# A change to a kernel

A Trainium2 kernel in raw Bass. Each change is traced through the code before it is run; then its result is given, and at the end why.

## The inputs

From the reference program:

~~~python
kernel_name = 'mk_decoder_postln_d1_seqx_r4_93de76'
~~~

The reference program's inputs, by name, type and shape:

~~~text
x: float32 [8, 256, 512]
ctx_2048: float32 [8, 256, 512]
L0_attn_Wq: float32 [512, 512]
L0_attn_Wk: float32 [512, 512]
L0_attn_Wv: float32 [512, 512]
L0_attn_Wo: float32 [512, 512]
L0_attn_Wdown: float32 [32, 32]
L0_attn_Wup: float32 [32, 32]
L0_xattn_decay: float32 [1, 16, 1]
L0_ffn_gate_cp: float32 [8134]
L0_ffn_up_cp: float32 [8134]
L0_ffn_down_cp: float32 [8134]
~~~

## The kernel

This version passes the check below. Parts that the changes do not touch are left out, as marked.

~~~python
import numpy as np
import concourse.bass as bass
from concourse import mybir
from contextlib import ExitStack
F32 = mybir.dt.float32
F32R = mybir.dt.float32r
U8 = mybir.dt.uint8
I32 = mybir.dt.int32
ALU = mybir.AluOpType
ACT = mybir.ActivationFunctionType
AX = mybir.AxisListType
P = 128
B, T, D = 8, 256, 512
H, DH = 16, 32
NTOK = B * T
TT = T // P
KT = D // P
MT = H * DH // P
HG = P // DH
INTER = 2048
EPS = 1e-5
NS = INTER * D
NC = max(16, int(NS / 128.9))
ROWS = NS // D
RT = ROWS // P
CELLS = D // P
WIN = 9
WIDE = 14
DRIFT = WIDE - WIN + 1
TGRP = 4
PAD = 8
TAPS = 6
CHUNK = 256
NCHUNK = INTER // CHUNK
JT = CHUNK // P
NB = NTOK // 512
def spline_tables():
# ... lines 38 to 41 left out
    I = (s0 * num) // den
# ... lines 43 to 46 left out
    L = I[:, 0]
# ... lines 48 to 72 left out
    U = np.zeros((P, CELLS, 2, P))
# ... lines 74 to 81 left out
TILESTEP = 4 * P * D * (NC - 1) // (NS - 1) // 4
GRPBASE = [(g * TGRP * P * D * (NC - 1)) // (NS - 1) for g in range(RT // TGRP)]
def attend(dve, sem, value):
    if not (isinstance(value, int) and value <= 0):
        dve.wait_ge(sem, value)
def build(nc, x_d, ctx_d, wq_d, wk_d, wv_d, wo_d, wdown_d, wup_d, decay_d, gate_d, up_d, down_d,
          coef_d, sel_d, u_d, mask_d, out_d):
    top = ExitStack()
    def sem(name):
        return top.enter_context(nc.semaphore(name))
    def sb(stack, name, shape, dt=F32):
        return stack.enter_context(nc.sbuf_tensor(name, shape, dt))
# ... lines 94 to 96 left out
    cps_d = nc.dram_tensor("padded_control_points", [3, PAD + NC + PAD], F32).ap()
    x2_d = nc.dram_tensor("x2", [P, NTOK // P, D], F32).ap()
    with top:
        bank = [top.enter_context(nc.psum_tensor(f"bank{i}", [P, 512], F32)) for i in range(8)]
        ident = sb(top, "ident", [P, P])
# ... lines 102 to 111 left out
        ffn(nc, sem, sb, bank, ident, half, splD, powers, mask_d, x2_d, out_v)
def setup(nc, sem, sb, bank, ident, splD, powers, half, wgt, cps_d,
          wq_d, wk_d, wv_d, wo_d, wdown_d, wup_d, gate_d, up_d, down_d, coef_d, sel_d, u_d):
    tmp = ExitStack()
# ... lines 116 to 128 left out
    dst = [sb(tmp, f"spline_coef_rows_{n}", [P, RT, P]) for n in range(3)]
# ... lines 130 to 137 left out
    with nc.Block() as block:
        def copy_coef(copy, i, eng):
            n, g = divmod(i, 4)
            src = bank[6 + i % 2][:]
            if n < 2:
                o = splD[n][:, g * 512:(g + 1) * 512]
            else:
                o = splD[n][:].rearrange("p (q o) -> p o q", q=4)[:, g * P:(g + 1) * P, :]
                src = src.rearrange("p (o q) -> p o q", q=4)
            copy(o, src).then_inc(s_dTc[i % 2], 1)
        @block.sync
        def _(sp):
            for n, (src) in enumerate((gate_d, up_d, down_d)):
                sp.dma_start(cps_d[n:n + 1, PAD:PAD + NC], src.rearrange("(a n) -> a n", a=1)).then_inc(s_pad, 16)
                for at, c in ((0, 0), (PAD + NC, NC - 1)):
                    end = bass.AP(src.tensor, c, [[0, 1], [0, PAD], [1, 1]])
                    sp.dma_start(cps_d[n:n + 1, at:at + PAD].rearrange("a (n c) -> a n c", c=1), end).then_inc(s_pad, 16)
            for n, src in zip("qk", (wq_d, wk_d)):
                sp.dma_start(raw[n][:], src.rearrange("(m p) d -> p m d", p=P)).then_inc(s_raw[n], 16)
            sp.dma_start(sel_words[:], sel_d).then_inc(s_coef, 16)
            sp.dma_start(coef[:], coef_d).then_inc(s_coef, 16)
            sp.wait_ge(s_pad, 9 * 16)
            for n in range(3):
                for g in range(RT // TGRP):
                    src = bass.AP(cps_d.tensor, n * (PAD + NC + PAD) + PAD + GRPBASE[g] - 2 - (DRIFT - 1) + 1,
                                  [[4, P], [TILESTEP, TGRP], [1, WIDE]])
                    sp.dma_start(wide[:, n, g * TGRP:(g + 1) * TGRP, :], src).then_inc(s_wide, 16)
        @block.gpsimd
        def _(pool):
            nc.gpsimd.memset(ident[:], 0.0).then_inc(s_ident0, 1)
            for i, v in enumerate((EPS, 1e-36, -0.5)):
                nc.gpsimd.memset(half[:, i, :], v)
            pool.wait_ge(s_ident0, 1)
            nc.gpsimd.affine_select(out=ident[:], in_=ident[:], compare_op=ALU.not_equal, fill=1.0,
                                    base=0, pattern=[[-1, P]], channel_multiplier=1).then_inc(s_ident, 1)
        @block.scalar
        def _(act):
            act.wait_ge(s_zero, 2)
            for src, dst_ in ((wdown_d, diag_down), (wup_d, diag_up)):
                for g in range(HG):
                    act.dma_start(dst_[g * DH:(g + 1) * DH, g * DH:(g + 1) * DH], src).then_inc(s_diag, 16)
            for n, src in zip("vo", (wv_d, wo_d)):
                act.dma_start(raw[n][:], src.rearrange("(m p) d -> p m d", p=P)).then_inc(s_raw[n], 16)
            act.dma_start(u_f[:], u_d).then_inc(s_u, 16)
            for i in range(16):
                if i >= 12:
                    act.wait_ge(s_woT, i - 11)
                    nc.scalar.copy(woT[:, i - 12, :], bank[4 + i % 2][:]).then_inc(s_woTc, 1)
            for i in range(16):
                act.wait_ge(s_fold, i + 1)
                n = "qkvo"[i // 4]
                if n == "q":
                    nc.scalar.mul(wgt[n][0][:, i % 4, :], bank[i % 4][:], float(DH) ** -0.5).then_inc(s_hi, 1)
                else:
                    nc.scalar.copy(wgt[n][0][:, i % 4, :], bank[i % 4][:]).then_inc(s_hi, 1)
            for i in range(0, 12, 2):
                act.wait_ge(s_dT, i + 1)
                copy_coef(nc.scalar.copy, i, act)
        @block.tensor
        def _(pe):
            pe.wait_ge(s_ident, 1)
            pe.wait_ge(s_raw["o"], 16)
            for m in range(MT):
                if m >= 2:
                    pe.wait_ge(s_woTc, m - 1)
                for k in range(KT):
                    last = nc.tensor.transpose(bank[4 + m % 2][:, k * P:(k + 1) * P], raw["o"][:, k, m * P:(m + 1) * P], ident[:])
                last.then_inc(s_woT, 1)
            pe.wait_ge(s_diag, 2 * HG * 16)
            for i in range(12):
                n, k = "qkv"[i // 4], i % 4
                if k == 0:
                    pe.wait_ge(s_raw[n], 16)
                if i >= 4:
                    pe.wait_ge(s_lo, i - 3)
                for m in range(MT):
                    last = nc.tensor.matmul(bank[k][:, m * P:(m + 1) * P], raw[n][:, m, k * P:(k + 1) * P],
                                            diag_down[:], start=True, stop=True)
                last.then_inc(s_fold, 1)
            pe.wait_ge(s_woTc, MT)
            pe.wait_ge(s_upT, 1)
            for m in range(MT):
                pe.wait_ge(s_lo, 12 + m - 3)
                nc.tensor.matmul(bank[m][:], diag_upT[:], woT[:, m, :], start=True, stop=True).then_inc(s_fold, 1)
            for i in range(12):
                n, g = divmod(i, 4)
                pe.wait_ge(s_dlo, n + 1)
                if i >= 2:
                    pe.wait_ge(s_dTc[i % 2], i // 2)
                for k in range(4):
                    last = nc.tensor.transpose(bank[6 + i % 2][:, k * P:(k + 1) * P], dst[n][:, 4 * g + k, :], ident[:])
                last.then_inc(s_dT, 1)
        @block.vector
        def _(dve):
            nc.vector.memset(diag_down[:], 0.0).then_inc(s_zero, 1)
            nc.vector.memset(diag_up[:], 0.0).then_inc(s_zero, 1)
            dve.wait_ge(s_diag, 2 * HG * 16)
            nc.vector.transpose(diag_upT[:], diag_up[:]).then_inc(s_upT, 1)
            dve.wait_ge(s_u, 16)
            nc.vector.tensor_copy(powers[:], u_f[:])
            for i in range(16):
                dve.wait_ge(s_hi, i + 1)
                n = "qkvo"[i // 4]
                hi, lo = wgt[n]
                nc.vector.scalar_tensor_tensor(lo[:, i % 4, :], bank[i % 4][:], float(DH) ** -0.5 if n == "q" else 1.0,
                                               hi[:, i % 4, :].bitcast(F32), ALU.mult, ALU.subtract).then_inc(s_lo, 1)
            dve.wait_ge(s_coef, 32)
            dve.wait_ge(s_wide, 12 * 16)
            for n in range(3):
                src = wide[:, n, :, :]
                nc.vector.tensor_copy(win[:, n, :, :], src[:, :, DRIFT - 1:DRIFT - 1 + WIN]).then_inc(s_win, 1)
                for d in range(1, DRIFT):
                    dve.wait_ge(s_win, n * DRIFT + d)
                    m = sel[:, d, :].rearrange("p (t o) -> p t o", o=1).to_broadcast([P, RT, WIN])
                    nc.vector.copy_predicated(win[:, n, :, :], m, src[:, :, DRIFT - 1 - d:DRIFT - 1 - d + WIN]).then_inc(s_win, 1)
            for n in range(3):
                dve.wait_ge(s_win, (n + 1) * DRIFT)
                for k in range(TAPS):
                    o = dsum[:, n, :, :] if k == 0 else dmul[:, k % 2, :, :]
                    w = win[:, n, :, k:k + CELLS].rearrange("p t (c o) -> p t c o", o=1).to_broadcast([P, RT, CELLS, 8])
                    if k >= 3:
                        dve.wait_ge(s_add, n * (TAPS - 1) + k - 2)
                    elif n:
                        dve.wait_ge(s_add, n * (TAPS - 1))
                    nc.vector.tensor_tensor(o.rearrange("p t (c e) -> p t c e", e=8),
                                            w, coef[:, k, :, :].rearrange("p t (c e) -> p t c e", e=8), ALU.mult).then_inc(s_mul, 1)
                    if k:
                        dve.wait_ge(s_mul, n * TAPS + k + 1)
                        if k > 1:
                            dve.wait_ge(s_add, n * (TAPS - 1) + k - 1)
                        nc.vector.tensor_tensor(dsum[:, n, :, :], dsum[:, n, :, :], o, ALU.add).then_inc(s_add, 1)
                dve.wait_ge(s_add, (n + 1) * (TAPS - 1))
                src = dsum[:, n, :, :].rearrange("p t (c o e) -> p (t c) o e", o=1, e=4).to_broadcast([P, RT * 8, 2, 4])
                o = dst[n][:].rearrange("p t (c r e) -> p (t c) r e", r=4, e=4)
                nc.vector.tensor_copy(o[:, :, 0:2, :].bitcast(F32R), src).then_inc(s_dhi, 1)
                dve.wait_ge(s_dhi, n + 1)
                nc.vector.tensor_tensor(o[:, :, 2:4, :].bitcast(F32R), src, o[:, :, 0:2, :], ALU.subtract).then_inc(s_dlo, 1)
            for i in range(1, 12, 2):
                dve.wait_ge(s_dT, i + 1)
                copy_coef(nc.vector.tensor_copy, i, dve)
    tmp.close()
def attention(nc, sem, sb, bank, ident, const, wgt, x_v, ctx_v, decay_d, x2_d):
    S, PJ, MI = bank[0:4], bank[4:7], bank[7]
    xin = sb("xin", [P, TT, D])
    xres = sb("xres", [P, TT, D])
    xT = sb("xT_hi", [P, KT, T], F32R), sb("xT_lo", [P, KT, T], F32R)
    stage = sb("qk_hi", [P, 2, T], F32R), sb("qk_lo", [P, 2, T], F32R)
    stack = sb("qk_stack", [P, MT, HG, 2, T], F32R)
    V = sb("V", [P, TT, D])
    probs = sb("probs", [P, HG, TT, T])
    probsT = sb("probsT", [P, HG, TT, T])
    nmax = sb("minus_max", [P, HG, TT])
    rsum = sb("row_sum", [P, TT, HG])
    rinv = sb("row_sum_inverse", [P, TT, P])
    Rb = sb("inverse_by_query", [P, T])
    y = sb("heads_out", [P, T])
    yT = sb("yT_hi", [P, MT, T], F32R), sb("yT_lo", [P, MT, T], F32R)
    cin = sb("ctx_in", [P, TT, D])
    csq = sb("ctx_squared_T", [P, KT, T])
    rsT = sb("recurrence_T", [P, KT, T])
    rs1 = sb("recurrence_plus_one", [P, TT, D])
    r1 = sb("residual", [P, TT, D])
    x2s = sb("x2_out", [P, TT, D])
    dec = sb("decay", [P, KT])
    st6 = sb("bn_stats", [P, 2, TT, 6])
    mv = sb("mean_var", [P, 2, TT, 2])
    ve = sb("var_eps", [P, 2, TT])
    rstd = sb("rstd", [P, 2, TT])
    behind = sb("behind", [P, 1])
    size, size1, scl, mu, q1, q2, keep, rkeep, e1, e2, e3 = (
        sb(n, [P, TT]) for n in "size size_one scale scaled_size q1 q2 keep rstd_kept eps1 eps2 eps3".split())
    names = ("xin xres ctx dec "
             "xt q k v s t r y ct rs o "
             "xh qh kh vc exp pta ra yh csq rs1 "
             "xl max ql kl ptv yv yl rinv scan r1 bn1 mv1 x1 t2 bn2 mv2 x2 "
             "size size1 scl ts keep rkeep "
             "ve1 rstd1 e1 e2 e3 ve2 rstd2 x2st").split()
    s = {n: sem(f"a_{n}") for n in names}
    s_stk = [sem(f"a_stack{m}") for m in range(MT)]
    NSTK = 24 * 16
    def inc(ins, name, by=1):
        ins.then_inc(s[name], by)
    def wait(eng, name, value):
        attend(eng, s[name], value)
    def pe_xt(pe, nb):
        wait(pe, "xin", 16 * nb + 16)
        for kp in range(2):
            wait(pe, "ptv", 8 * (nb - 1))
            wait(pe, "xl", 2 * nb - 2 + kp + 1)
            for k2 in range(2):
                for t in range(TT):
                    k = 2 * kp + k2
                    last = nc.tensor.transpose(S[2 + kp][:, k2 * T + t * P:k2 * T + (t + 1) * P],
                                               xin[:, t, k * P:(k + 1) * P], ident[:])
            inc(last, "xt")
    def three(pe, out, w, x, first, last):
        (wh, wl), (xh, xl) = w, x
        nc.tensor.matmul(out, wh, xh, start=first, stop=False)
        nc.tensor.matmul(out, wh, xl, start=False, stop=False)
        return nc.tensor.matmul(out, wl, xh, start=False, stop=last)
    def pe_qk(pe, nb, m):
        if m == 0:
            wait(pe, "xh", 2 * nb + 2)
            wait(pe, "xl", 2 * nb + 2)
            wait(pe, "r1", 2 * (nb - 1))
        for i, (n, low) in enumerate((("q", "ql"), ("k", "kl"))):
            wait(pe, low, 4 * nb + m)
            for k in range(KT):
                last = three(pe, PJ[i][:, 0:T], [w[:, k, m * P:(m + 1) * P] for w in wgt[n]],
                             [x[:, k, :] for x in xT], k == 0, k == KT - 1)
            inc(last, n)
    def pe_v(pe, nb):
        for t in range(TT):
            wait(pe, "ql" if t == 0 else "kl", 4 * nb + 4)
            for k in range(KT):
                last = three(pe, PJ[t][:], [x[:, k, t * P:(t + 1) * P] for x in xT],
                             [w[:, k, :] for w in wgt["v"]], k == 0, k == KT - 1)
            inc(last, "v")
    def pe_s(pe, b, m):
        pe.wait_ge(s_stk[m], NSTK * b + NSTK)
        if m == 0:
            wait(pe, "rs1", 2 * b)
            wait(pe, "xh", 2 * b + 4) if not isinstance(b, int) or b < B - 1 else None
            wait(pe, "xl", 2 * b + 4) if not isinstance(b, int) or b < B - 1 else None
        for g in range(HG):
            wait(pe, "pta" if g < 2 else "ptv", 8 * b + 2 * m)
            for t in range(TT):
                last = nc.tensor.matmul(S[g][:, t * T:(t + 1) * T], stack[:, m, g, 0, t * P:(t + 1) * P],
                                        stack[:, m, g, 1, :], start=True, stop=True)
            inc(last, "s")
    def pe_t(pe, b, m):
        for g in range(HG):
            wait(pe, "exp", 32 * b + 8 * m + 2 * g + 2)
            for kt in range(TT):
                for t in range(TT):
                    last = nc.tensor.transpose(S[g][:, kt * T + t * P:kt * T + (t + 1) * P],
                                               probs[:, g, t, kt * P:(kt + 1) * P], ident[:])
            inc(last, "t")
        wait(pe, "rinv", 4 * b + m + 1)
        wait(pe, "yv", 4 * b + m)
        for t in range(TT):
            last = nc.tensor.transpose(MI[:, T + t * P:T + (t + 1) * P], rinv[:, t, :], ident[:])
        inc(last, "r")
    def pe_pv(pe, b, m):
        wait(pe, "ra", 4 * b + m + 1)
        if m == 0:
            wait(pe, "vc", 2 * b + 2)
        for kt in range(TT):
            for g in range(HG):
                if kt == 0:
                    wait(pe, "pta" if g < 2 else "ptv", 8 * b + 2 * m + g % 2 + 1)
                h = HG * m + g
                last = nc.tensor.matmul(MI[g * DH:(g + 1) * DH, 0:T], V[:, kt, h * DH:(h + 1) * DH],
                                        probsT[:, g, kt, :], start=kt == 0, stop=kt == TT - 1)
        inc(last, "y")
    def pe_ct(pe, b, kp):
        if kp == 0:
            wait(pe, "ctx", 16 * b + 16)
        wait(pe, "csq", 2 * b + kp)
        for k2 in range(2):
            for t in range(TT):
                k = 2 * kp + k2
                last = nc.tensor.transpose(PJ[2][:, k2 * T + t * P:k2 * T + (t + 1) * P],
                                           cin[:, t, k * P:(k + 1) * P], ident[:])
        inc(last, "ct")
    def pe_rs(pe, b):
        wait(pe, "scan", 4 * b + 4)
        wait(pe, "pta", 8 * b + 8)
        for t in range(TT):
            for k in range(KT):
                last = nc.tensor.transpose(S[t][:, k * P:(k + 1) * P], rsT[:, k, t * P:(t + 1) * P], ident[:])
            inc(last, "rs")
    def pe_o(pe, b, last_batch):
        wait(pe, "yh", 4 * b + 4)
        wait(pe, "yl", 4 * b + 4)
        for t in range(TT):
            if not last_batch:
                wait(pe, "vc", 2 * b + 2 + t + 1)
            for m in range(MT):
                last = three(pe, PJ[t][:], [v[:, m, t * P:(t + 1) * P] for v in yT],
                             [w[:, m, :] for w in wgt["o"]], m == 0, m == MT - 1)
            inc(last, "o")
    def pe_batch(pe, b, proj=True, xt=True):
        for m in range(MT):
            pe_s(pe, b, m)
            if m < 2:
                pe_ct(pe, b, m)
            if proj:
                pe_qk(pe, b + 1, m)
            pe_t(pe, b, m)
            pe_pv(pe, b, m)
        pe_rs(pe, b)
        if proj:
            pe_v(pe, b + 1)
        if xt:
            pe_xt(pe, b + 2)
        pe_o(pe, b, not proj)
    def act_xh(act, nb):
        for kp in range(2):
            wait(act, "xt", 2 * nb + kp + 1)
            if kp == 0:
                wait(act, "v", 2 * nb)
            inc(nc.scalar.copy(xT[0][:, 2 * kp:2 * kp + 2, :], S[2 + kp][:].rearrange("p (k t) -> p k t", k=2)), "xh")
    def act_qkh(act, nb, m):
        for i, n in enumerate("qk"):
            wait(act, n, 4 * nb + m + 1)
            if i == 0:
                if m:
                    act.wait_ge(s_stk[m - 1], NSTK * nb + NSTK)
                else:
                    attend(act, s_stk[MT - 1], NSTK * nb)
            inc(nc.scalar.copy(stage[0][:, i, :], PJ[i][:, 0:T]), n + "h")
    def act_v(act, nb):
        for t in range(TT):
            wait(act, "v", 2 * nb + t + 1)
            wait(act, "y", 4 * nb)
            inc(nc.scalar.copy(V[:, t, :], PJ[t][:]), "vc")
    def act_exp(act, b, m):
        for g in range(HG):
            wait(act, "max", 16 * b + 4 * m + g + 1)
            for t in range(TT):
                inc(nc.scalar.activation(probs[:, g, t, :], S[g][:, t * T:(t + 1) * T], ACT.Exp,
                                         bias=nmax[:, g, t:t + 1], accum_out=rsum[:, t, g:g + 1]), "exp")
    def act_yh(act, b, m):
        wait(act, "yv", 4 * b + m + 1)
        if m == 0:
            wait(act, "o", 2 * b)
        inc(nc.scalar.copy(yT[0][:, m, :], y[:]), "yh")
    def act_batch(act, b, proj=True, xt=True):
        for m in range(MT):
            act_exp(act, b, m)
            if m:
                act_yh(act, b, m - 1)
            if m < 2:
                wait(act, "ct", 2 * b + m + 1)
                wait(act, "scan", 4 * b)
                inc(nc.scalar.activation(csq[:, 2 * m:2 * m + 2, :], PJ[2][:].rearrange("p (k t) -> p k t", k=2),
                                         ACT.Square), "csq")
            if proj:
                act_qkh(act, b + 1, m)
            for g in range(2):
                wait(act, "t", 16 * b + 4 * m + g + 1)
                inc(nc.scalar.copy(probsT[:, g, :, :], S[g][:].rearrange("p (k t) -> p k t", k=2)), "pta")
            wait(act, "r", 4 * b + m + 1)
            inc(nc.scalar.copy(Rb[:], MI[:, T:2 * T]), "ra")
        act_yh(act, b, MT - 1)
        for t in range(TT):
            wait(act, "rs", 2 * b + t + 1)
            wait(act, "t2", 2 * b)
            inc(nc.scalar.activation(rs1[:, t, :], S[t][:], ACT.Copy, bias=1.0), "rs1")
        if proj:
            act_v(act, b + 1)
        if xt:
            act_xh(act, b + 2)
    def dve_xl(dve, nb):
        for kp in range(2):
            wait(dve, "xh", 2 * nb + kp + 1)
            inc(nc.vector.tensor_tensor(xT[1][:, 2 * kp:2 * kp + 2, :], S[2 + kp][:].rearrange("p (k t) -> p k t", k=2),
                                        xT[0][:, 2 * kp:2 * kp + 2, :].bitcast(F32), ALU.subtract), "xl")
    def dve_qkl(dve, nb, m):
        for i, n in enumerate("qk"):
            wait(dve, n + "h", 4 * nb + m + 1)
            inc(nc.vector.tensor_tensor(stage[1][:, i, :], PJ[i][:, 0:T], stage[0][:, i, :].bitcast(F32),
                                        ALU.subtract), n + "l")
    def dve_y(dve, b, m):
        wait(dve, "y", 4 * b + m + 1)
        wait(dve, "ra", 4 * b + m + 1)
        wait(dve, "yl", 4 * b + m)
        inc(nc.vector.tensor_tensor(y[:], MI[:, 0:T], Rb[:], ALU.mult), "yv")
    def dve_yl(dve, b, m):
        wait(dve, "yh", 4 * b + m + 1)
        inc(nc.vector.tensor_tensor(yT[1][:, m, :], y[:], yT[0][:, m, :].bitcast(F32), ALU.subtract), "yl")
    def norm_stats(dve, b, i, ready):
        for t in range(TT):
            wait(dve, ready, 2 * b + t + 1)
            inc(nc.vector.bn_stats(st6[:, i, t, :], r1[:, t, :]), f"bn{i + 1}")
        wait(dve, f"x{i + 1}", 2 * b)
        wait(dve, f"bn{i + 1}", 2 * b + 2)
        nc.vector.memset(behind[:], 0.0)
        for t in range(TT):
            inc(nc.vector.bn_aggr(mv[:, i, t, :], st6[:, i, t, :]), f"mv{i + 1}")
    def norm_apply(dve, b, i, out, inverse):
        for t in range(TT):
            inc(nc.vector.tensor_scalar(out[:, t, :], r1[:, t, :], mv[:, i, t, 0:1], inverse[:, t:t + 1],
                                        ALU.subtract, ALU.mult), f"x{i + 1}")
    def dve_norms(dve, b, part):
        if part == 0:
            norm_stats(dve, b, 0, "r1")
        elif part == 1:
            wait(dve, "rstd1", b + 1)
            norm_apply(dve, b, 0, r1, rstd[:, 0, :])
            wait(dve, "rs1", 2 * b + 2)
            for t in range(TT):
                wait(dve, "x1", 2 * b + t + 1)
                inc(nc.vector.tensor_tensor(r1[:, t, :], r1[:, t, :], rs1[:, t, :], ALU.mult), "t2")
        elif part == 2:
            wait(dve, "t2", 2 * b + 2)
            inc(nc.vector.tensor_reduce(size[:], r1[:], AX.X, ALU.max, apply_absolute_value=True), "size")
            wait(dve, "size", b + 1)
            inc(nc.vector.tensor_scalar(size1[:], size[:], 1.0, None, ALU.max), "size1")
            wait(dve, "size1", b + 1)
            wait(dve, "e1", b)
            inc(nc.vector.reciprocal(scl[:], size1[:]), "scl")
            wait(dve, "scl", b + 1)
            for t in range(TT):
                inc(nc.vector.tensor_scalar(r1[:, t, :], r1[:, t, :], scl[:, t:t + 1], None, ALU.mult), "ts")
            norm_stats(dve, b, 1, "ts")
            inc(nc.vector.tensor_scalar(mu[:], size1[:], 2.0 ** -64, None, ALU.mult), "keep")
            wait(dve, "mv2", 2 * b + 2)
            wait(dve, "keep", 4 * b + 1)
            inc(nc.vector.tensor_tensor(q1[:], mv[:, 1, :, 1], mu[:], ALU.mult), "keep")
            wait(dve, "keep", 4 * b + 2)
            inc(nc.vector.tensor_tensor(q2[:], q1[:], mu[:], ALU.mult), "keep")
            wait(dve, "keep", 4 * b + 3)
            inc(nc.vector.tensor_scalar(keep[:], q2[:], 1.0 / D, None, ALU.is_lt), "keep")
        else:
            wait(dve, "rstd2", b + 1)
            wait(dve, "keep", 4 * b + 4)
            inc(nc.vector.tensor_tensor(rkeep[:], rstd[:, 1, :], keep[:], ALU.mult), "rkeep")
            wait(dve, "rkeep", b + 1)
            wait(dve, "x2st", 16 * b)
            norm_apply(dve, b, 1, x2s, rkeep)
    def dve_batch(dve, b, proj=True, xt=True, post=True):
        for m in range(MT):
            for g in range(HG):
                wait(dve, "s", 16 * b + 4 * m + g + 1)
                inc(nc.vector.tensor_reduce(nmax[:, g, :], S[g][:].rearrange("p (t k) -> p t k", t=TT),
                                            AX.X, ALU.max, negate=True), "max")
            if m:
                dve_y(dve, b, m - 1)
            if m:
                dve_yl(dve, b, m - 1)
            if proj:
                dve_qkl(dve, b + 1, m)
            wait(dve, "exp", 32 * b + 8 * m + 8)
            wait(dve, "r", 4 * b + m)
            src = rsum[:].rearrange("p t (g o) -> p t g o", o=1).to_broadcast([P, TT, HG, DH])
            inc(nc.vector.reciprocal(rinv[:].rearrange("p t (g o) -> p t g o", g=HG), src), "rinv")
            for g in range(2, HG):
                wait(dve, "t", 16 * b + 4 * m + g + 1)
                inc(nc.vector.tensor_copy(probsT[:, g, :, :], S[g][:].rearrange("p (k t) -> p k t", k=2)), "ptv")
            if m == 2:
                wait(dve, "csq", 2 * b + 2)
                wait(dve, "rs", 2 * b)
                for k in range(KT):
                    inc(nc.vector.tensor_tensor_scan(rsT[:, k, :], dec[:, k:k + 1].to_broadcast([P, T]),
                                                     csq[:, k, :], 0.0, ALU.mult, ALU.add), "scan")
            if post:
                dve_norms(dve, b - 1, m)
        dve_y(dve, b, MT - 1)
        dve_yl(dve, b, MT - 1)
        if xt:
            dve_xl(dve, b + 2)
        wait(dve, "xres", 16 * b + 16)
        if post:
            wait(dve, "x2", 2 * b)
        for t in range(TT):
            wait(dve, "o", 2 * b + t + 1)
            inc(nc.vector.tensor_tensor(r1[:, t, :], PJ[t][:], xres[:, t, :], ALU.add), "r1")
    def pool_rstd1(pool, b):
        wait(pool, "mv1", 2 * b + 2)
        inc(nc.gpsimd.tensor_tensor(ve[:, 0, :], mv[:, 0, :, 1], const[:, 0, :], ALU.add), "ve1")
        wait(pool, "ve1", b + 1)
        inc(nc.gpsimd.tensor_tensor(rstd[:, 0, :], ve[:, 0, :], const[:, 2, :], ALU.pow), "rstd1")
    def pool_rstd2(pool, b):
        wait(pool, "scl", b + 1)
        inc(nc.gpsimd.tensor_tensor(e1[:], scl[:], scl[:], ALU.mult), "e1")
        wait(pool, "e1", b + 1)
        inc(nc.gpsimd.tensor_tensor(e2[:], e1[:], const[:, 0, :], ALU.mult), "e2")
        wait(pool, "e2", b + 1)
        inc(nc.gpsimd.tensor_tensor(e3[:], e2[:], const[:, 1, :], ALU.add), "e3")
        wait(pool, "e3", b + 1)
        wait(pool, "mv2", 2 * b + 2)
        inc(nc.gpsimd.tensor_tensor(ve[:, 1, :], mv[:, 1, :, 1], e3[:], ALU.add), "ve2")
        wait(pool, "ve2", b + 1)
        inc(nc.gpsimd.tensor_tensor(rstd[:, 1, :], ve[:, 1, :], const[:, 2, :], ALU.pow), "rstd2")
    def sp_stack(sp, nb, m):
        wait(sp, "kl", 4 * nb + m + 1)
        hi, lo = stage
        for g in range(HG):
            src, dst = slice(g * DH, (g + 1) * DH), lambda j: slice(j * DH, (j + 1) * DH)
            for j, q, k in ((0, hi, hi), (1, lo, hi), (2, hi, lo), (3, lo, lo)):
                if q is k:
                    sp.dma_start(stack[dst(j), m, g, :, :].bitcast(F32), q[src, :, :].bitcast(F32)).then_inc(s_stk[m], 16)
                else:
                    sp.dma_start(stack[dst(j), m, g, 0, :].bitcast(F32), q[src, 0, :].bitcast(F32)).then_inc(s_stk[m], 16)
                    sp.dma_start(stack[dst(j), m, g, 1, :].bitcast(F32), k[src, 1, :].bitcast(F32)).then_inc(s_stk[m], 16)
    def at(v, b):
        return v[:, bass.ds(b, 1), :, :].rearrange("p o t d -> p (o t) d")
    def sp_batch(sp, b, proj=True):
        for m in range(MT):
            if proj:
                sp_stack(sp, b + 1, m)
    def pool_batch(pool, b, proj=True, xt=True, post=True):
        wait(pool, "r1", 2 * b)
        inc(pool.dma_start(xres[:], at(x_v, b)), "xres", 16)
        if xt:
            wait(pool, "xt", 2 * b + 4)
            inc(pool.dma_start(xin[:], at(x_v, b + 2)), "xin", 16)
        if post:
            pool_rstd1(pool, b - 1)
        if proj:
            wait(pool, "ct", 2 * b + 2)
            inc(pool.dma_start(cin[:], at(ctx_v, b + 1)), "ctx", 16)
        if post:
            pool_rstd2(pool, b - 1)
            pool_store(pool, b - 1)
    def pool_store(pool, b):
        wait(pool, "x2", 2 * b + 2)
        inc(pool.dma_start(x2_d[:, bass.ds(2 * b, 2), :], x2s[:]), "x2st", 16)
    with nc.Block() as block:
        @block.tensor
        def _(pe):
            pe_xt(pe, 0)
            for m in range(MT):
                pe_qk(pe, 0, m)
            pe_v(pe, 0)
            pe_xt(pe, 1)
            pe_batch(pe, 0)
            with pe.Fori(1, B - 2) as b:
                pe_batch(pe, b)
            pe_batch(pe, B - 2, xt=False)
            pe_batch(pe, B - 1, proj=False, xt=False)
        @block.scalar
        def _(act):
            act_xh(act, 0)
            for m in range(MT):
                act_qkh(act, 0, m)
            act_v(act, 0)
            act_xh(act, 1)
            act_batch(act, 0)
            with act.Fori(1, B - 2) as b:
                act_batch(act, b)
            act_batch(act, B - 2, xt=False)
            act_batch(act, B - 1, proj=False, xt=False)
        @block.vector
        def _(dve):
            dve_xl(dve, 0)
            for m in range(MT):
                dve_qkl(dve, 0, m)
            dve_xl(dve, 1)
            wait(dve, "dec", 4 * 16)
            dve_batch(dve, 0, post=False)
            with dve.Fori(1, B - 2) as b:
                dve_batch(dve, b)
            dve_batch(dve, B - 2, xt=False)
            dve_batch(dve, B - 1, proj=False, xt=False)
            for part in range(4):
                dve_norms(dve, B - 1, part)
        @block.gpsimd
        def _(pool):
            inc(pool.dma_start(xin[:], at(x_v, 0)), "xin", 16)
            inc(pool.dma_start(cin[:], at(ctx_v, 0)), "ctx", 16)
            wait(pool, "xt", 2)
            inc(pool.dma_start(xin[:], at(x_v, 1)), "xin", 16)
            pool_batch(pool, 0, post=False)
            with pool.Fori(1, B - 2) as b:
                pool_batch(pool, b)
            pool_batch(pool, B - 2, xt=False)
            pool_batch(pool, B - 1, proj=False, xt=False)
            pool_rstd1(pool, B - 1)
            pool_rstd2(pool, B - 1)
            pool_store(pool, B - 1)
            wait(pool, "x2st", 16 * B)
        @block.sync
        def _(sp):
            for g in range(HG):
                src = bass.AP(decay_d.tensor, g, [[0, DH], [HG, KT], [1, 1]])
                inc(sp.dma_start(dec[g * DH:(g + 1) * DH, :].rearrange("p (k o) -> p k o", o=1), src,
                                 allow_slow_non_contiguous=True), "dec", 16)
            for m in range(MT):
                sp_stack(sp, 0, m)
            sp_batch(sp, 0)
            with sp.Fori(1, B - 2) as b:
                sp_batch(sp, b)
            sp_batch(sp, B - 2)
def ffn(nc, sem, sb_, bank, ident, const, splD, powers, mask_d, x2_d, out_v):
    st = ExitStack()
    def sb(*a):
        return sb_(st, *a)
    mask_words = sb("piece_mask", [P, CELLS * ROWS // 4], I32)
    mask = mask_words[:].bitcast(U8).rearrange("p (t r) -> p t r", t=CELLS)
    acc = sb("acc", [P, NTOK // P, D])
    xT = sb("x2T_hi", [P, KT, NTOK], F32R), sb("x2T_lo", [P, KT, NTOK], F32R)
    gu = [(sb(f"gate_up_hi{i}", [P, 2, CELLS, CHUNK], F32R), sb(f"gate_up_lo{i}", [P, 2, CELLS, CHUNK], F32R)) for i in range(2)]
    dn = [(sb(f"down_hi{i}", [P, JT, D], F32R), sb(f"down_lo{i}", [P, JT, D], F32R)) for i in range(2)]
    wt = sb("weights", [P, 2, CHUNK])
# ... lines 725 to 735 left out
    G, U, Dn, WA, WB = bank[0], bank[1], bank[2:6], bank[6], bank[7]
    names = ("mask acc xt xh xl "
             "wg wd "
             "wga wda "
             "wgs wds "
             "mg md "
             "wgh wdh wgl wdl "
             "g u d silu hm hh hl add bn mv ve rstd y out").split()
    s = {n: sem(f"f_{n}") for n in names}
    def inc(ins, name, by=1):
        ins.then_inc(s[name], by)
    def wait(eng, name, value):
        attend(eng, s[name], value)
    def pe_wg(pe, c, n):
        wait(pe, "wds", NB * c + n)
        for piece, bk in ((0, WA), (1, WB)):
            for w in range(2):
                last = nc.tensor.matmul(bk[:, w * CHUNK:(w + 1) * CHUNK], powers[:, n, piece, :],
                                        splD[w][:, bass.ds(c * CHUNK, CHUNK)], start=True, stop=True)
        inc(last, "wg")
    def down_cell(u, n):
        return JT * u + n // 2, n % 2
    def pe_wd(pe, q, u, c, n):
        wait(pe, "wgs", NB * c + n + 1)
        t, hf = down_cell(u, n)
        for piece, bk in ((0, WA), (1, WB)):
            last = nc.tensor.matmul(bk[:, 0:CHUNK], powers[:, t, piece, :],
                                    splD[2][:, bass.ds(q * D + hf * CHUNK, CHUNK)], start=True, stop=True)
        inc(last, "wd")
    def act_wa(act, c, n):
        wait(act, "wg", NB * c + n + 1)
        wait(act, "wgl", NB * c + n)
        inc(nc.scalar.copy(wt[:], WA[:].rearrange("p (w i) -> p w i", w=2)), "wga")
    def act_wh(act, u, c, n):
        wait(act, "wgs", NB * c + n + 1)
        if n == 0:
            wait(act, "d", 4 * NB * (c - 1))
        inc(nc.scalar.copy(gu[u][0][:, :, n, :], wt[:]), "wgh")
    def act_wda(act, c, n):
        wait(act, "wd", NB * c + n + 1)
        wait(act, "wdl", NB * c + n)
        inc(nc.scalar.copy(wd[:], WA[:, 0:CHUNK]), "wda")
    def act_wdh(act, u, c, n):
        wait(act, "wds", NB * c + n + 1)
        _, hf = down_cell(u, n)
        inc(nc.scalar.copy(dn[u][0][:, n // 2, hf * CHUNK:(hf + 1) * CHUNK], wd[:]), "wdh")
    def dve_ws(dve, c, n):
        wait(dve, "mg", NB * c + n + 1)
        wait(dve, "wga", NB * c + n + 1)
        nc.vector.memset(behind[:], 0.0)
        m = mgu[:].rearrange("p (o i) -> p o i", o=1).to_broadcast([P, 2, CHUNK])
        inc(nc.vector.copy_predicated(wt[:], m, WB[:].rearrange("p (w i) -> p w i", w=2)), "wgs")
    def dve_wds(dve, c, n):
        wait(dve, "md", NB * c + n + 1)
        wait(dve, "wda", NB * c + n + 1)
        nc.vector.memset(behind[:], 0.0)
        inc(nc.vector.copy_predicated(wd[:], mdn[:], WB[:, 0:CHUNK]), "wds")
    def pool_masks(pool, q, u, c, n):
        wait(pool, "wgs", NB * c + n)
        inc(nc.gpsimd.tensor_copy(mgu[:], mask[:, n, bass.ds(c * CHUNK, CHUNK)]), "mg")
        wait(pool, "wds", NB * c + n)
        t, hf = down_cell(u, n)
        m = mask[:, t, :].rearrange("p (o q) -> p q o", q=4)[:, bass.ds(q, 1), hf * CHUNK:(hf + 1) * CHUNK]
        inc(nc.gpsimd.tensor_copy(mdn[:], m.rearrange("p q o -> p (q o)")), "md")
    def pool_wl(pool, u, c, n):
        wait(pool, "wgh", NB * c + n + 1)
        inc(nc.gpsimd.tensor_tensor(gu[u][1][:, :, n, :], wt[:], gu[u][0][:, :, n, :].bitcast(F32), ALU.subtract), "wgl")
        _, hf = down_cell(u, n)
        o = slice(hf * CHUNK, (hf + 1) * CHUNK)
        wait(pool, "wdh", NB * c + n + 1)
        inc(nc.gpsimd.tensor_tensor(dn[u][1][:, n // 2, o], wd[:], dn[u][0][:, n // 2, o].bitcast(F32), ALU.subtract), "wdl")
    def make_first(eng, step):
        for n in range(NB):
            step(eng, n)
    def three(out, w, x, first, last):
        (wh, wl), (xh, xl) = w, x
        nc.tensor.matmul(out, wh, xh, start=first, stop=False)
        nc.tensor.matmul(out, wh, xl, start=False, stop=False)
        return nc.tensor.matmul(out, wl, xh, start=False, stop=last)
    def pe_step(pe, u, c, n, q_next, more):
# ... lines 816 to 818 left out
        for j in range(JT):
            for w, (bk, name) in enumerate(((G, "g"), (U, "u"))):
                wait(pe, "silu" if w == 0 else "hm", JT * i + j)
                for k in range(KT):
                    last = three(bk[:], [v[:, w, k, j * P:(j + 1) * P] for v in gu[u]],
# ... lines 824 to 868 left out
    def dve_norm(dve, n):
        for t in range(4):
            wait(dve, "add", 4 * (NB * (NCHUNK - 1) + n) + t + 1)
            inc(nc.vector.bn_stats(st6[:, t, :], acc[:, 4 * n + t, :]), "bn")
        for t in range(4):
            wait(dve, "bn", 4 * n + t + 1)
            wait(dve, "y", 4 * n)
            inc(nc.vector.bn_aggr(mv[:, t, :], st6[:, t, :]), "mv")
        wait(dve, "rstd", n + 1)
        for t in range(4):
            o = acc[:, 4 * n + t, :]
            inc(nc.vector.tensor_scalar(o, o, mv[:, t, 0:1], rstd[:, t:t + 1], ALU.subtract, ALU.mult), "y")
    with nc.Block() as block:
        @block.sync
        def _(sp):
            for n in range(NB):
                inc(sp.dma_start(acc[:, 4 * n:4 * n + 4, :], x2_d[:, 4 * n:4 * n + 4, :]), "acc", 16)
            for n in range(NB):
                for t in range(4):
                    wait(sp, "y", 4 * n + t + 1)
                    inc(sp.dma_start(out_v[:, 4 * n + t, :], acc[:, 4 * n + t, :]), "out", 16)
            wait(sp, "out", 16 * 4 * NB)
        @block.tensor
        def _(pe):
            for t in range(NTOK // P):
                if t % 4 == 0:
                    wait(pe, "acc", 16 * NB)
                if t >= 4:
                    wait(pe, "xl", t - 3)
                for k in range(KT):
                    last = nc.tensor.transpose(bank[t % 4][:, k * P:(k + 1) * P], acc[:, t, k * P:(k + 1) * P], ident[:])
                inc(last, "xt")
            for n in range(NB):
                pe_wg(pe, 0, n)
                pe_wd(pe, 0, 0, 0, n)
            wait(pe, "xh", NTOK // P)
            wait(pe, "xl", NTOK // P)
            with pe.Fori(0, NCHUNK // 2 - 1) as cc:
                for u in range(2):
                    for n in range(NB):
                        pe_step(pe, u, 2 * cc + u, n, cc + u, True)
            for u in range(2):
                for n in range(NB):
                    pe_step(pe, u, NCHUNK - 2 + u, n, NCHUNK // 2 - 1, u == 0)
        @block.scalar
        def _(act):
            inc(act.dma_start(mask_words[:], mask_d), "mask", 16)
            for t in range(NTOK // P):
                wait(act, "xt", t + 1)
                inc(nc.scalar.copy(xT[0][:, :, t * P:(t + 1) * P], bank[t % 4][:].rearrange("p (k t) -> p k t", k=KT)), "xh")
            for n in range(NB):
                act_wa(act, 0, n)
                act_wh(act, 0, 0, n)
                act_wda(act, 0, n)
                act_wdh(act, 0, 0, n)
            with act.Fori(0, NCHUNK // 2 - 1) as cc:
                for u in range(2):
                    for n in range(NB):
                        act_step(act, u, 2 * cc + u, n, True)
            for u in range(2):
                for n in range(NB):
                    act_step(act, u, NCHUNK - 2 + u, n, u == 0)
        @block.vector
        def _(dve):
            for t in range(NTOK // P):
                wait(dve, "xh", t + 1)
                inc(nc.vector.tensor_tensor(xT[1][:, :, t * P:(t + 1) * P], bank[t % 4][:].rearrange("p (k t) -> p k t", k=KT),
                                            xT[0][:, :, t * P:(t + 1) * P].bitcast(F32), ALU.subtract), "xl")
            for n in range(NB):
                dve_ws(dve, 0, n)
                dve_wds(dve, 0, n)
            with dve.Fori(0, NCHUNK // 2 - 1) as cc:
                for u in range(2):
                    for n in range(NB):
                        dve_step(dve, u, 2 * cc + u, n, cc + u, True)
            for u in range(2):
                for n in range(NB):
                    dve_step(dve, u, NCHUNK - 2 + u, n, NCHUNK // 2 - 1, u == 0)
                    if u:
                        dve_norm(dve, n)
        @block.gpsimd
        def _(pool):
            wait(pool, "mask", 16)
            for n in range(NB):
                pool_masks(pool, 0, 0, 0, n)
                pool_wl(pool, 0, 0, n)
            with pool.Fori(0, NCHUNK // 2 - 1) as cc:
                for u in range(2):
                    for n in range(NB):
                        pool_masks(pool, cc + u, 1 - u, 2 * cc + u + 1, n)
                        pool_wl(pool, 1 - u, 2 * cc + u + 1, n)
            for n in range(NB):
                pool_masks(pool, NCHUNK // 2 - 1, 1, NCHUNK - 1, n)
                pool_wl(pool, 1, NCHUNK - 1, n)
            for n in range(NB):
                wait(pool, "mv", 4 * n + 4)
                inc(nc.gpsimd.tensor_tensor(ve[:], mv[:, :, 1], const[:, 0, :], ALU.add), "ve")
                wait(pool, "ve", n + 1)
                inc(nc.gpsimd.tensor_tensor(rstd[:], ve[:], const[:, 2, :], ALU.pow), "rstd")
    st.close()
_INS = ["x", "ctx_2048", "L0_attn_Wq", "L0_attn_Wk", "L0_attn_Wv", "L0_attn_Wo", "L0_attn_Wdown",
        "L0_attn_Wup", "L0_xattn_decay", "L0_ffn_gate_cp", "L0_ffn_up_cp", "L0_ffn_down_cp"]
def kernel(**inputs):
    import concourse.bacc as _bacc
    from concourse.bass_utils import run_bass_kernel_spmd as _run
    nc = _bacc.Bacc("TRN2", target_bir_lowering=False, num_devices=1)
    arrays = {f"in_{n}": np.ascontiguousarray(inputs[n]) for n in _INS}
    for name, table in zip(("coef", "sel", "powers", "mask"), spline_tables()):
        arrays[f"const_{name}"] = np.ascontiguousarray(table)
    args = [nc.dram_tensor(n, a.shape, mybir.dt.from_np(a.dtype), kind="ExternalInput").ap() for n, a in arrays.items()]
    args.append(nc.dram_tensor("out_x", (B, T, D), F32, kind="ExternalOutput").ap())
    build(nc, *args)
    r = _run(nc, [arrays], core_ids=[0])
    return r.results[0]["out_x"]
~~~

## The check

Each version is built for the chip and then run in the instruction-level simulator with its race detector on. The run must end, and the outputs must be finite and agree with the reference within bounds. A version can fail by a data race, a semaphore race, a deadlock, NaN or inf, wrong values, a read of memory that it has not written, or a refusal by the build. The simulator fills memory that was never written with NaN and refuses most reads of bytes that still belong to an earlier tile.

## Change 1, to the kernel above

~~~diff
--- before.py
+++ after.py
@@ -281,14 +281,15 @@
     xin = sb("xin", [P, TT, D])
     xres = sb("xres", [P, TT, D])
     xT = sb("xT_hi", [P, KT, T], F32R), sb("xT_lo", [P, KT, T], F32R)
-    stage = sb("qk_hi", [P, 2, T], F32R), sb("qk_lo", [P, 2, T], F32R)
-    stack = sb("qk_stack", [P, MT, HG, 2, T], F32R)
+    stage = sb("qk_parts", [P, 4, 2, T], F32R)
+    stack = sb("qk_stack", [3 * DH, MT // 2, HG, 2, 2, T], F32R)
     V = sb("V", [P, TT, D])
     probs = sb("probs", [P, HG, TT, T])
     probsT = sb("probsT", [P, HG, TT, T])
     nmax = sb("minus_max", [P, HG, TT])
     rsum = sb("row_sum", [P, TT, HG])
-    rinv = sb("row_sum_inverse", [P, TT, P])
+    rinv = sb("row_sum_inverse", [P, TT, HG])
+    rwide = sb("row_sum_inverse_wide", [P, TT, P])
     Rb = sb("inverse_by_query", [P, T])
     y = sb("heads_out", [P, T])
     yT = sb("yT_hi", [P, MT, T], F32R), sb("yT_lo", [P, MT, T], F32R)
@@ -304,17 +305,18 @@
     ve = sb("var_eps", [P, 2, TT])
     rstd = sb("rstd", [P, 2, TT])
     behind = sb("behind", [P, 1])
+    ones = sb("ones", [P, TT, HG, DH])
     size, size1, scl, mu, q1, q2, keep, rkeep, e1, e2, e3 = (
         sb(n, [P, TT]) for n in "size size_one scale scaled_size q1 q2 keep rstd_kept eps1 eps2 eps3".split())
     names = ("xin xres ctx dec "
              "xt q k v s t r y ct rs o "
              "xh qh kh vc exp pta ra yh csq rs1 "
-             "xl max ql kl ptv yv yl rinv scan r1 bn1 mv1 x1 t2 bn2 mv2 x2 "
+             "xl max ql kl ptv yv yl rinv rwide scan r1 bn1 mv1 x1 t2 bn2 mv2 x2 "
              "size size1 scl ts keep rkeep "
              "ve1 rstd1 e1 e2 e3 ve2 rstd2 x2st").split()
     s = {n: sem(f"a_{n}") for n in names}
-    s_stk = [sem(f"a_stack{m}") for m in range(MT)]
-    NSTK = 24 * 16
+    s_stk = [sem(f"a_stack{i}") for i in range(MT // 2)]
+    NSTK = 3 * HG * 16
     def inc(ins, name, by=1):
         ins.then_inc(s[name], by)
     def wait(eng, name, value):
@@ -354,7 +356,8 @@
                              [w[:, k, :] for w in wgt["v"]], k == 0, k == KT - 1)
             inc(last, "v")
     def pe_s(pe, b, m):
-        pe.wait_ge(s_stk[m], NSTK * b + NSTK)
+        if m % 2 == 0:
+            pe.wait_ge(s_stk[m // 2], NSTK * b + NSTK)
         if m == 0:
             wait(pe, "rs1", 2 * b)
             wait(pe, "xh", 2 * b + 4) if not isinstance(b, int) or b < B - 1 else None
@@ -362,8 +365,8 @@
         for g in range(HG):
             wait(pe, "pta" if g < 2 else "ptv", 8 * b + 2 * m)
             for t in range(TT):
-                last = nc.tensor.matmul(S[g][:, t * T:(t + 1) * T], stack[:, m, g, 0, t * P:(t + 1) * P],
-                                        stack[:, m, g, 1, :], start=True, stop=True)
+                last = nc.tensor.matmul(S[g][:, t * T:(t + 1) * T], stack[:, m // 2, g, 0, m % 2, t * P:(t + 1) * P],
+                                        stack[:, m // 2, g, 1, m % 2, :], start=True, stop=True)
             inc(last, "s")
     def pe_t(pe, b, m):
         for g in range(HG):
@@ -373,10 +376,10 @@
                     last = nc.tensor.transpose(S[g][:, kt * T + t * P:kt * T + (t + 1) * P],
                                                probs[:, g, t, kt * P:(kt + 1) * P], ident[:])
             inc(last, "t")
-        wait(pe, "rinv", 4 * b + m + 1)
+        wait(pe, "rwide", 4 * b + m + 1)
         wait(pe, "yv", 4 * b + m)
         for t in range(TT):
-            last = nc.tensor.transpose(MI[:, T + t * P:T + (t + 1) * P], rinv[:, t, :], ident[:])
+            last = nc.tensor.transpose(MI[:, T + t * P:T + (t + 1) * P], rwide[:, t, :], ident[:])
         inc(last, "r")
     def pe_pv(pe, b, m):
         wait(pe, "ra", 4 * b + m + 1)
@@ -441,12 +444,11 @@
     def act_qkh(act, nb, m):
         for i, n in enumerate("qk"):
             wait(act, n, 4 * nb + m + 1)
-            if i == 0:
-                if m:
-                    act.wait_ge(s_stk[m - 1], NSTK * nb + NSTK)
-                else:
-                    attend(act, s_stk[MT - 1], NSTK * nb)
-            inc(nc.scalar.copy(stage[0][:, i, :], PJ[i][:, 0:T]), n + "h")
+            if i == 0 and m == 0:
+                attend(act, s_stk[1], NSTK * nb)
+            elif i == 0 and m == 2:
+                act.wait_ge(s_stk[0], NSTK * nb + NSTK)
+            inc(nc.scalar.copy(stage[:, 2 * i, m % 2, :], PJ[i][:, 0:T]), n + "h")
     def act_v(act, nb):
         for t in range(TT):
             wait(act, "v", 2 * nb + t + 1)
@@ -497,7 +499,7 @@
     def dve_qkl(dve, nb, m):
         for i, n in enumerate("qk"):
             wait(dve, n + "h", 4 * nb + m + 1)
-            inc(nc.vector.tensor_tensor(stage[1][:, i, :], PJ[i][:, 0:T], stage[0][:, i, :].bitcast(F32),
+            inc(nc.vector.tensor_tensor(stage[:, 2 * i + 1, m % 2, :], PJ[i][:, 0:T], stage[:, 2 * i, m % 2, :].bitcast(F32),
                                         ALU.subtract), n + "l")
     def dve_y(dve, b, m):
         wait(dve, "y", 4 * b + m + 1)
@@ -570,9 +572,8 @@
             if proj:
                 dve_qkl(dve, b + 1, m)
             wait(dve, "exp", 32 * b + 8 * m + 8)
-            wait(dve, "r", 4 * b + m)
-            src = rsum[:].rearrange("p t (g o) -> p t g o", o=1).to_broadcast([P, TT, HG, DH])
-            inc(nc.vector.reciprocal(rinv[:].rearrange("p t (g o) -> p t g o", g=HG), src), "rinv")
+            wait(dve, "rwide", 4 * b + m)
+            inc(nc.vector.reciprocal(rinv[:], rsum[:]), "rinv")
             for g in range(2, HG):
                 wait(dve, "t", 16 * b + 4 * m + g + 1)
                 inc(nc.vector.tensor_copy(probsT[:, g, :, :], S[g][:].rearrange("p (k t) -> p k t", k=2)), "ptv")
@@ -613,34 +614,39 @@
         inc(nc.gpsimd.tensor_tensor(rstd[:, 1, :], ve[:, 1, :], const[:, 2, :], ALU.pow), "rstd2")
     def sp_stack(sp, nb, m):
         wait(sp, "kl", 4 * nb + m + 1)
-        hi, lo = stage
         for g in range(HG):
-            src, dst = slice(g * DH, (g + 1) * DH), lambda j: slice(j * DH, (j + 1) * DH)
-            for j, q, k in ((0, hi, hi), (1, lo, hi), (2, hi, lo), (3, lo, lo)):
-                if q is k:
-                    sp.dma_start(stack[dst(j), m, g, :, :].bitcast(F32), q[src, :, :].bitcast(F32)).then_inc(s_stk[m], 16)
-                else:
-                    sp.dma_start(stack[dst(j), m, g, 0, :].bitcast(F32), q[src, 0, :].bitcast(F32)).then_inc(s_stk[m], 16)
-                    sp.dma_start(stack[dst(j), m, g, 1, :].bitcast(F32), k[src, 1, :].bitcast(F32)).then_inc(s_stk[m], 16)
+            for j, (q, k) in enumerate(((0, 2), (1, 2), (0, 3))):
+                sp.dma_start(stack[j * DH:(j + 1) * DH, m // 2, g, :, :, :].bitcast(F32),
+                             stage[g * DH:(g + 1) * DH, q:k + 1:k - q, :, :].bitcast(F32)).then_inc(s_stk[m // 2], 16)
     def at(v, b):
         return v[:, bass.ds(b, 1), :, :].rearrange("p o t d -> p (o t) d")
     def sp_batch(sp, b, proj=True):
-        for m in range(MT):
-            if proj:
-                sp_stack(sp, b + 1, m)
+        if proj:
+            sp_stack(sp, b + 1, 1)
+            sp_stack(sp, b + 1, 3)
+    def pool_rwide(pool, b, m):
+        wait(pool, "r", 4 * b + m)
+        wait(pool, "rinv", 4 * b + m + 1)
+        src = rinv[:].rearrange("p t (g o) -> p t g o", o=1).to_broadcast([P, TT, HG, DH])
+        inc(nc.gpsimd.tensor_tensor(rwide[:].rearrange("p t (g o) -> p t g o", g=HG), src, ones[:], ALU.mult), "rwide")
     def pool_batch(pool, b, proj=True, xt=True, post=True):
         wait(pool, "r1", 2 * b)
         inc(pool.dma_start(xres[:], at(x_v, b)), "xres", 16)
         if xt:
             wait(pool, "xt", 2 * b + 4)
             inc(pool.dma_start(xin[:], at(x_v, b + 2)), "xin", 16)
+        pool_rwide(pool, b, 0)
         if post:
             pool_rstd1(pool, b - 1)
+        pool_rwide(pool, b, 1)
         if proj:
             wait(pool, "ct", 2 * b + 2)
             inc(pool.dma_start(cin[:], at(ctx_v, b + 1)), "ctx", 16)
+        pool_rwide(pool, b, 2)
         if post:
             pool_rstd2(pool, b - 1)
+        pool_rwide(pool, b, 3)
+        if post:
             pool_store(pool, b - 1)
     def pool_store(pool, b):
         wait(pool, "x2", 2 * b + 2)
@@ -687,6 +693,7 @@
         @block.gpsimd
         def _(pool):
             inc(pool.dma_start(xin[:], at(x_v, 0)), "xin", 16)
+            nc.gpsimd.memset(ones[:], 1.0)
             inc(pool.dma_start(cin[:], at(ctx_v, 0)), "ctx", 16)
             wait(pool, "xt", 2)
             inc(pool.dma_start(xin[:], at(x_v, 1)), "xin", 16)
@@ -705,8 +712,8 @@
                 src = bass.AP(decay_d.tensor, g, [[0, DH], [HG, KT], [1, 1]])
                 inc(sp.dma_start(dec[g * DH:(g + 1) * DH, :].rearrange("p (k o) -> p k o", o=1), src,
                                  allow_slow_non_contiguous=True), "dec", 16)
-            for m in range(MT):
-                sp_stack(sp, 0, m)
+            sp_stack(sp, 0, 1)
+            sp_stack(sp, 0, 3)
             sp_batch(sp, 0)
             with sp.Fori(1, B - 2) as b:
                 sp_batch(sp, b)
~~~

### Trace

1. The hunks, in order.
- `stage` becomes one `[P, 4, 2, T]` tile. `stack` becomes `[96, 2, HG, 2, 2, T]`. `rinv` shrinks to `[P, TT, HG]`, and `rwide` is new.
- `ones` and the semaphore `rwide` are new. `s_stk` has 2 entries, with `NSTK = 3*4*16 = 192`.
- `pe_s` waits only on even m and indexes `m // 2`, `m % 2`.
- `pe_t` waits for and reads `rwide`.
- `act_qkh` and `dve_qkl` use the new `stage` indices, and the Act waits on `s_stk` move.
- In `dve_batch` the reciprocal is narrow, and its wait on `r` becomes a wait on `rwide`.
- `sp_stack` issues 12 DMAs per pair of m. `sp_batch` and the prologue call it for m = 1 and 3.
- `pool_rwide` is new, at four places in `pool_batch`. A memset of `ones` is added.

2. Are the parts right? Act writes index `2*i`: q hi at 0, k hi at 2. DVE writes `2*i + 1`: q lo at 1, k lo at 3. The slice `q:k + 1:k - q` gives {0,2} from 0:3:2, {1,2} from 1:3:1 and {0,3} from 0:4:3. Block j thus holds (qh,kh), (ql,kh), (qh,kl). Both sides of each DMA are [32, 2, 2, 256], and the destination's dims are q/k, m parity, token. `pe_s` reads `stack[:, m // 2, g, 0, m % 2, ...]` against `[..., 1, m % 2, :]`, with K = 96 from partition 0 and N = 256. The values match. Only lo·lo is dropped, the same three-product form that `three` uses, so the numeric loss is small.

3. `s_stk` counts. One `sp_stack` call makes 4·3 = 12 increments of 16, or 192. For nb = 0, pair 0 starts at `kl >= 2` and pair 1 at `kl >= 4`; for nb = 3 at 14 and 16. `pe_s(b, 0)` needs 192(b+1) on entry 0, and `pe_s(b, 2)` the same on entry 1. The odd m follow on the same queue. The counts agree.

4. Can Act overwrite `stage` under a DMA? Parity slot 0 is rewritten at m = 0 after `attend(act, s_stk[1], NSTK * nb)`, the full count of the previous pair 1. It is rewritten at m = 2 after `s_stk[0] >= NSTK*nb + NSTK`. Slot 1, written at m = 1 and 3, follows those waits in Act's stream. DVE's lo writes wait for `qh`/`kh`, which come later still. For nb = 0, m = 0 the value is 0 and the wait is skipped. These accesses are ordered.

5. Can a DMA overwrite `stack` while PE reads it? Pair 0 of b+1 starts after `kl >= 4(b+1)+2`, so after `pe_qk(b + 1, 1)`, which follows `pe_s(b, 1)` on PE. Pair 1 follows `pe_qk(b + 1, 3)`, after `pe_s(b, 3)`. The Trainium skill's TensorE page has matmuls completing in program order, so both pairs are covered. The same chain puts the next 192 increments after PE's earlier wait was met, so increments of different batches cannot mix in one wait. Act's waits are safe likewise: the next entry-0 group needs `kl` from nb+1, and the entry-1 group of nb needs `kl` from m = 3, both after Act has passed.

6. Does the Act wait at m = 2 deadlock? In the prologue Act needs `s_stk[0] >= 192`; SP needs `kl >= 2`, which needs only m = 0 and 1 of PE, Act and DVE. SP does `sp_stack(0, 1)` before waiting for `kl >= 4`. Inside batch b, `dve_qkl(b + 1, 1)` comes before Act's m = 2. There is no cycle.

7. The reciprocal chain. DVE waits `rwide >= 4b+m` and writes `rinv`; Pool waits `r >= 4b+m` and `rinv >= 4b+m+1`, then writes `rwide`; PE waits `rwide >= 4b+m+1`, and its last transpose increments `r`. For b = 0, m = 0 this is 0; 0 and 1; 1. For b = 3, m = 2 it is 14; 14 and 15; 15. The last, b = 7, m = 3, is 31; 31 and 32; 32. Both buffers are covered for write after read and read after write.

8. What did DVE's removed wait on `r` also order? `Rb` is guarded by `r`, and PE's transposes by `yv >= 4b+m`, both kept. `MI` is kept apart by `ra` in `pe_pv` and `yv` in `pe_t`. `rsum` is rewritten by Act only after a `max` that DVE issues behind the reciprocal, as it stood before. Nothing else leaned on it.

9. Pool order, middle trip b = 3. `xt >= 10` was reached by `pe_xt(4)` in batch 2. `rwide(3,0)` needs `rinv >= 13`, issued by DVE before norms part 0. `pool_rstd1(2)` needs `mv1 >= 6`, from part 0; DVE's `ptv` before it needs only `t`, which `pe_t` signals before its `rwide` wait. `rwide(3,1)` needs `rinv` 14, before part 1. `ct >= 8` comes before `pe_t(3, 1)`. `rwide(3,2)` needs 15, before part 2. `pool_rstd2(2)` needs part 2's `scl` and `mv2`. `rwide(3,3)` needs 16, before part 3, which needs the `rstd2` already produced. The store follows part 3. No cycle closes. Batches 0 and 7 only drop some of these steps.

10. Space, in bytes per partition. Nine 4096 tiles give 36864. `xT`, `stage`, `probs`, `probsT`, `yT` give 40960. `stack` is 32768, and `rwide`, `Rb`, `y`, `ones` are 4096. The sum is 114688, plus about 400 of small tiles. Outside, by their uses, the weights are 65536, `splD` 24576, `powers` 4096 and `ident` 512, together 94720. The total is about 209800 against about 208 KiB. The growth is 5152. It fits, though `build` is partly unseen.

11. Operand rules. `pool_rwide` multiplies two SBUF fp32 tensors of [P, 2, 4, 32] into SBUF, with no PSUM operand. The narrow reciprocal has equal shapes. Pool and DVE may block each other on the shared port, which costs time only.

12. Who orders `memset(ones[:], 1.0)` before its first read? It has no semaphore, while the code elsewhere guards same-engine reads. Each Q7 core serves the same 16 partitions in both instructions; the Trainium skill's GPSIMD page warns only of partitions that a different core wrote. Pool's later xin DMA also feeds `pe_xt(pe, 1)`, then `pe_s(0, 0)`, `max`, `exp` and `rinv >= 1`, which Pool waits on. Whether the detector counts Pool's DMA issue as behind the memset is not printed. This stays the weakest spot.

13. Weighing. Layout, counts, reuse and order all close. The riskiest new access is the unsignalled read of `ones`, closed by same-core order and, through the xin DMA, by `wait(pool, "rinv", 4 * b + m + 1)`. The `stage` reuse is closed by `act.wait_ge(s_stk[0], NSTK * nb + NSTK)`. The forecast is a pass, with a data race on `ones` as the main alternative.

Verdict before the run: it passes the check (chance of passing: 80 in 100).

### Result

The version failed with a data race.

~~~text
RaceCondition: Single-core race (core 0)
READ(ones) without proper synchronization with prior op WRITE(ones) which is Pool instruction #12, but this READ is only synchronized with Pool instructions through #10.
Prior Instruction I-3539 :  PL Memset out=[dt.float32@ones_set:[[256, 128], [1, 256]]] mode=Const constant=1065353216 
Current Instruction I-3547 :  PL TensorTensor wait:S[a_rinv]>=1 out=[dt.float32@row_sum_inverse_wide_set:[[256, 128], [1, 256]]] in=[dt.float32@row_sum_inverse_set:[[8, 128], [1, 8], [0, 32]], dt.float32@ones_set:[[256, 128], [1, 256]]] op=AluOpType.mult  update:S[a_rwide]++1
~~~

## Trying a fix

Step 12 looked at this pair but judged it ordered. The current instruction I-3547, the multiply of `pool_rwide`, reads `ones` after `a_rinv` >= 1; the prior instruction I-3539, Pool #12, writes it. The read is ordered only behind Pool instructions through #10. `nc.gpsimd.memset(ones[:], 1.0)`, added by the change, increments nothing. The second xin DMA, issued after `wait(pool, "xt", 2)`, does lead through `xt`, `s`, `max` and `exp` to `rinv`, but its completion does not report the memset's completion. The repair here signals the memset itself and waits for that signal before the first `pool_rwide`. One wait ahead of batch 0 serves every trip, since `ones` is never rewritten. `rinv` and `rwide` already have semaphores in both directions, so no printed neighbour shares the slip.

~~~diff
--- before.py
+++ after.py
@@ -314,5 +314,5 @@
              "xl max ql kl ptv yv yl rinv rwide scan r1 bn1 mv1 x1 t2 bn2 mv2 x2 "
              "size size1 scl ts keep rkeep "
-             "ve1 rstd1 e1 e2 e3 ve2 rstd2 x2st").split()
+             "ve1 rstd1 e1 e2 e3 ve2 rstd2 x2st ones").split()
     s = {n: sem(f"a_{n}") for n in names}
     s_stk = [sem(f"a_stack{i}") for i in range(MT // 2)]
@@ -694,8 +694,9 @@
         def _(pool):
             inc(pool.dma_start(xin[:], at(x_v, 0)), "xin", 16)
-            nc.gpsimd.memset(ones[:], 1.0)
+            inc(nc.gpsimd.memset(ones[:], 1.0), "ones")
             inc(pool.dma_start(cin[:], at(ctx_v, 0)), "ctx", 16)
             wait(pool, "xt", 2)
             inc(pool.dma_start(xin[:], at(x_v, 1)), "xin", 16)
+            wait(pool, "ones", 1)
             pool_batch(pool, 0, post=False)
             with pool.Fori(1, B - 2) as b:
~~~

The memset's completion raises `a_ones` to 1, and Pool waits for it before any `pool_rwide`, so all later reads of `ones` are ordered. The wait depends on nothing but an earlier Pool instruction, so it cannot deadlock. Semaphores return to the count before the change: two added names against two fewer `s_stk` entries. No memory is added. The remaining risk is a second fault hidden behind this one, in `stage`, `stack` or the dropped low product; their counts close. Chance of passing: 88 in 100.

The patched version passed the check.

The pass confirms that a completion signal on the memset, waited for before batch 0, closes the fault; the patched version was not run on a chip. It cures the fault and keeps every part of the change. The wait also stands ahead of batch 0's `xres` and `xin` DMA issues, which do not need it; it could stand just before the first `pool_rwide(pool, b, 0)`.

## Why change 1 failed

The rule comes from the message: a read needs synchronization with the write of its bytes, on the same engine too. Before the change there was no `ones`; DVE's reciprocal broadcast `rsum` itself.

On a chip only the checker is likely to object (not run): both instructions start at the same partition, so each Q7 core reads what it wrote. The GPSIMD skill page warns of partitions that a different core wrote.

The trace in hindsight. Step 12 found the right place, "It has no semaphore, while the code elsewhere guards same-engine reads", named same-core order and Pool's later xin DMA, and left the pair open as "the weakest spot". It did not itself judge the pair ordered, as the text of the fix says; step 13 did, when it called the read closed by those two. For the check neither sufficed. `setup` showed the contrary habit: `nc.gpsimd.memset(ident[:], 0.0).then_inc(s_ident0, 1)` and `pool.wait_ge(s_ident0, 1)` before `affine_select`, again on all 128 partitions. `pool_rstd1` likewise waits on `ve1` before its next Pool op.

Step 8 closed the reuse of `rsum` by DVE issue order. A chain of completions orders it too: `rinv`, then `rwide`, then PE's wait before the next `pe_s`, `max` and `exp`. Its result stands.

The step 10 total and growth of 5152 recount correctly.

To carry over. When a change adds a buffer that one instruction fills and a later one reads, on the same engine too, look for a completion signal that covers the fill and a wait for it before the read.
